# A change to a kernel

A Trainium2 kernel in raw Bass. Each change is traced through the code before it is run; then its result is given, and at the end why.

## The inputs

From the reference program:

~~~python
kernel_name = 'mk_decoder_preln_d1_seqx_r8_5bb291'
~~~

The reference program's inputs, by name, type and shape:

~~~text
x: float32 [8, 256, 128]
ctx_1024: float32 [8, 256, 128]
L0_attn_norm_w: float32 [128]
L0_attn_Wq: float32 [128, 1024]
L0_attn_Wkv: float32 [128, 2048]
L0_attn_Wout: float32 [1024, 128]
L0_attn_Wg: float32 [128, 16]
L0_ffn_Wg: float32 [128, 12]
L0_ffn_Wup: float32 [12, 128, 512]
L0_ffn_bup: float32 [12, 512]
L0_ffn_Wdown: float32 [12, 512, 128]
L0_ffn_bdown: float32 [12, 128]
~~~

## The kernel

This version passes the check below. Parts that the changes do not touch are left out, as marked.

~~~python
from contextlib import ExitStack
import numpy as np
import concourse.bass as bass
from concourse import mybir
F32 = mybir.dt.float32
F32R = mybir.dt.float32r
BF16 = mybir.dt.bfloat16
I32 = mybir.dt.int32
ALU = mybir.AluOpType
ACT = mybir.ActivationFunctionType
AX = mybir.AxisListType
P = 128
B, S, D = 8, 256, 128
T = S // P
NT = B * T
H, DH = 16, 64
PAIRS = H // 2
BLOCKS = 3
RH, RD = 16, 8
HALF = RH * RD * RD // 2
E, HID, TOPK = 12, 512, 3
HC = HID // P
N = B * S
SLOTS = 256
HALVES = SLOTS // P
TILES = (N * TOPK + E * (SLOTS - 1)) // SLOTS
EARLY = -(-((B - 2) * S * TOPK - E * (SLOTS - 1)) // SLOTS)
LATE = TILES - EARLY
DEPTH = 6
ROUNDS = -(-LATE // DEPTH)
CAP = N + SLOTS
PAD = S + SLOTS
ROWS = E * CAP + SLOTS
ROW = D + 2
SKIP = 1 << 20
FOUT = 4
SCALE = DH ** -0.5
# ... lines 38 to 44 left out
def retention_tables():
# ... lines 46 to 55 left out
    for s, g in ((scale, decay), (1.0 / scale, 1.0 / decay)):
        for f, w in ((np.cos(angle), np.ones(RD)), (np.sin(angle), sign)):
            t = np.repeat(f.astype(np.float64) * s, 2, axis=1) * w
            out.append((g[:, :, None] * t[:, None, :]).reshape(S, RH * RD))
    return np.stack(out).reshape(4, T, P, D).transpose(2, 0, 1, 3).astype(np.float32).copy()
def bc(ap, dim, n):
    shape = list(ap.shape)
    return ap.unsqueeze(dim).broadcast_to(shape[:dim] + [n] + shape[dim:])
def decoder(nc, x, ctx, norm_w, wq, wkv, wout, wg, f_wg, f_wup, f_bup, f_wdown, f_bdown, tables, out):
    with ExitStack() as stack:
        def sb(name, shape, dt=F32):
            return stack.enter_context(nc.sbuf_tensor(name, shape, dt))
        def bank(name):
            return stack.enter_context(nc.psum_tensor(name, [P, 512], F32))
        def sem(name):
            return stack.enter_context(nc.semaphore(name))
        x_all = sb("x_all", [P, NT, D])
        wq_sb = sb("wq_sb", [P, H * DH])
        wkv_sb = sb("wkv_sb", [P, 2 * H * DH])
        wout_sb = sb("wout_sb", [P, PAIRS, D])
        wg_sb = sb("wg_sb", [P, H])
        fwg_sb = sb("fwg_sb", [P, E])
        normw_sb = sb("normw_sb", [P, 1])
# ... lines 79 to 88 stand in the diff
        xN_hi = sb("xN_hi", [P, S], F32R)
        xN_lo = sb("xN_lo", [P, S], F32R)
        qk = sb("qk", [P, 2, S])
        ident = sb("ident", [P, P])
        ident16 = sb("ident16", [P, P], BF16)
        mask16 = sb("mask16", [P, 2, P], BF16)
        tri = sb("tri", [P, P])
        ones = sb("ones", [P, P])
        tri_r = sb("tri_r", [P, P], F32R)
        ones_r = sb("ones_r", [P, P], F32R)
        st6 = sb("st6", [P, NT, 6])
        mv = sb("mv", [P, NT, 2])
        rs1 = sb("rs1", [P, NT])
        ms = sb("ms", [P, NT])
        nwt = sb("nwt", [P, NT])
        nwa = sb("nwa", [P, NT])
        nwy = sb("nwy", [P, NT])
        xrn = sb("xrn", [P, T, D])
        gexp = sb("gexp", [P, T, H])
        gate1 = sb("gate1", [P, T, H])
        gate = sb("gate", [P, T, H])
        v_sb = sb("v_sb", [P, T, H, DH])
        nmx = sb("nmx", [P, 2, 2, 2])
# ... lines 112 to 117 left out
        x1b = sb("x1b", [P, T, D])
        x2b = sb("x2b", [P, T, D])
# ... lines 120 to 123 left out
        xn2 = sb("xn2", [P, T, D])
        xc3 = sb("xc3", [P, T, D])
        xn3 = sb("xn3", [P, T, D])
        xn3T = sb("xn3T", [P, S])
        ctx_b = sb("ctx_b", [P, T, D])
        kq1 = sb("kq1", [P, T, D])
        kq2 = sb("kq2", [P, T, D])
        kt = sb("kt", [P, T, D])
        qt = sb("qt", [P, T, D])
        kv = sb("kv", [P, T, 2, HALF])
        sum4 = sb("sum4", [P, HALF // RD, 4])
        sum2 = sb("sum2", [P, HALF // RD, 2])
        prod = sb("prod", [P, 2, HALF])
        ret = sb("ret", [P, T, D])
# ... lines 138 to 156 left out
        same = sb("same", [P, T, TOPK, E])
        samew = sb("samew", [P, T, TOPK, E])
        slot_i = sb("slot_i", [P, T, TOPK], I32)
        result_row = sb("result_row", [P, T, TOPK], I32)
        packed = sb("packed", [P, T, TOPK, ROW])
        padding = sb("padding", [P, PAD // P, ROW])
        count = sb("count", [P, E])
        steps256 = sb("steps256", [P, N // SLOTS])
        more = sb("more", [P, E, N // SLOTS])
        tiles_of = sb("tiles_of", [P, E])
        upto = sb("upto", [P, E, E])
        uptot = sb("uptot", [P, E, E])
        ends = sb("ends", [P, E])
        tau = sb("tau", [P, ROUNDS * DEPTH])
        real = sb("real", [P, ROUNDS * DEPTH])
        held = sb("held", [P, DEPTH])
        landed = sb("landed", [P, DEPTH], I32)
        past = sb("past", [P, LATE, E])
        moved = sb("moved", [P, LATE, E])
        eid = sb("eid", [P, LATE])
        rows = sb("rows", [P, LATE])
        whole = sb("whole", [P, E])
        begun = sb("begun", [P, E])
        ahead = sb("ahead", [P, E])
        used = sb("used", [P, E])
        base = sb("base", [P, E + 1])
        jump = sb("jump", [P, E])
        tau256 = sb("tau256", [P, LATE])
# ... lines 185 to 205 stand in the diff
        kv_last = wkv_sb[:, :].rearrange("p (t a n) -> p t a n", t=T, a=2)
        spare = sb("spare", [P, 1])
        spare_p = sb("spare_p", [P, 3 + T * TOPK])
        sc = stack.enter_context(nc.psum_tensor("sc", [P, 3, 512], F32))
        zb = bank("zb")
        tb = [bank("tb_a"), bank("tb_b")]
        ob = bank("ob")
        xb = bank("xb")
        ffn_up = [[sc[:, 0, :], sc[:, 2, :]], tb]
        ffn_T = sc[:, 1, :]
        def state_bank(b, half):
            return ob if b == B - 1 and half else xb
        def ffn_out(n):
            return ob if n > 1 and n % 2 == 0 else zb
        FIRST, OTHERS = slice(0, P), slice(P, H * DH)
        LAST_CHAIN = 3
        def score_bank(w, h):
# ... lines 223 to 232 stand in the diff
        consts_v = sem("consts_v")
        tables_ready = sem("tables_ready")
        pe_bup, a_bup, a_wqk = sem("pe_bup"), sem("a_bup"), sem("a_wqk")
        stat1 = sem("stat1")
        pe_S, pe_T, pe_PV, pe_Z, pe_XT, pe_G, pe_V, pe_OUT, pe_RET, pe_XN, pe_LG = (
            sem(n) for n in ("pe_S", "pe_T", "pe_PV", "pe_Z", "pe_XT", "pe_G", "pe_V", "pe_OUT",
                             "pe_RET", "pe_XN", "pe_LG"))
        v_nm, v_split, v_xlo, v_rg, v_norm, v_V, v_x1, v_x2, v_xn2, v_ret, v_xc3, v_xn3, v_lg, v_dl, v_xrn, v_chain = (
            sem(n) for n in ("v_nm", "v_split", "v_xlo", "v_rg", "v_norm", "v_V", "v_x1", "v_x2", "v_xn2", "v_ret", "v_xc3", "v_xn3",
                             "v_lg", "v_dl", "v_xrn", "v_chain"))
        a_P, a_PA, a_qk, a_hi_wv, a_PT, a_V, a_xT, a_xN, a_ge, a_xn3T, a_el = (
            sem(n) for n in ("a_P", "a_PA", "a_qk", "a_hi_wv", "a_PT", "a_V", "a_xT", "a_xN", "a_ge", "a_xn3T", "a_el"))
        a_kv, v_kv = sem("a_kv"), sem("v_kv")
        p_kv, p_q, p_sum, p_ret, p_pack, p_keep, p_cell, p_chain = (
            sem(n) for n in ("p_kv", "p_q", "p_sum", "p_ret", "p_pack", "p_keep", "p_cell", "p_chain"))
        pe_CNT, v_hit, v_filled, v_slot, v_pad, v_first, v_plan, v_fin = (sem(n) for n in ("pe_CNT", "v_hit", "v_filled", "v_slot", "v_pad", "v_first", "v_plan", "v_fin"))
        f_row = sem("f_row")
        f_T, f_hi, f_w, f_xg, f_up, f_gelu, f_dn, f_y, f_out = (
            sem(n) for n in ("f_T", "f_hi", "f_w", "f_xg", "f_up", "f_gelu", "f_dn", "f_y", "f_out"))
        xs = nc.dram_tensor("tokens_by_expert", (ROWS, ROW), F32, kind="Internal").ap()
        ys = nc.dram_tensor("results_by_token", (TOPK * N, D), F32, kind="Internal").ap()
        def at(b, per, k):
            if isinstance(b, tuple):
# ... lines 256 to 259 left out
                eng.wait_ge(s, value)
        def back(b):
            return (b[0], b[1] - 1) if isinstance(b, tuple) else b - 1
        def after(b):
            return (b[0], b[1] + 1) if isinstance(b, tuple) else b + 1
        def tile_of(b, t):
            return (b[0] * T + (b[1] * T + t)) if isinstance(b, tuple) else b * T + t
        def lagged(cur, prev, s, lag):
            b = cur if s >= lag else prev
            if b is None:
                return None
            return b, (s - lag) % PAIRS
        block = stack.enter_context(nc.Block())
        @block.sync
        def _(sp):
            x_v = x.rearrange("b (t p) d -> p (b t) d", p=P)
            sp.dma_start(x_all[:, 0:T, :], x_v[:, 0:T, :]).then_inc(ld_x, 16)
            sp.dma_start(wkv_sb[:, 0:H * DH], wkv[:, 0:H * DH]).then_inc(ld_wk, 16)
            sp.dma_start(wkv_sb[:, H * DH:], wkv[:, H * DH:]).then_inc(ld_wv, 16)
            sp.dma_start(x_all[:, T:NT, :], x_v[:, T:NT, :]).then_inc(ld_xs, 16)
            sp.dma_start(tab[:, :, :, :], tables).then_inc(ld_tab, 16)
            sp.dma_start(ctx_b[:, :, :], ctx[0].rearrange("(t p) d -> p t d", p=P)).then_inc(ld_ctx, 16)
            sp.dma_start(wout_sb[:, :, :], wout.rearrange("(c p) d -> p c d", p=P)).then_inc(ld_wo, 16)
# ... lines 283 to 308 stand in the diff
            sp.wait_ge(v_pad, 1)
            with sp.Fori(0, E) as i:
                r = sp.value_load(pad_row[0:1, bass.ds(i, 1)], min_val=0, max_val=E * CAP - PAD)
                sp.dma_start(xs[bass.ds(r, PAD), :].rearrange("(a p) w -> p a w", p=P), padding[:, :, :]).then_inc(padded, 16)
            for n in range(DEPTH, EARLY):
                load(n, first_plan, n)
            sp.wait_ge(v_plan, 1)
            for n in range(EARLY, TILES):
                load(n, plan, n - EARLY)
            sp.wait_ge(v_plan, 2)
            reached = [sp.value_load(landed[0:1, j:j + 1], min_val=HALVES * 16,
                                     max_val=len(range((EARLY + j) % DEPTH, TILES, DEPTH)) * HALVES * 16) for j in range(DEPTH)]
            for j in range(DEPTH):
                sp.wait_ge(scattered[(EARLY + j) % DEPTH], reached[j])
            y_v = ys.rearrange("(k n p) d -> p k n d", k=TOPK, p=P)
            for c in range(NT // FOUT):
                for k in range(TOPK):
                    n = slice(c * FOUT, (c + 1) * FOUT)
                    sp.dma_start(y3[c][:, k, :, :], y_v[:, k, n, :]).then_inc(ld_y[c], 16)
            out_v = out.rearrange("b (t p) d -> p (b t) d", p=P)
            for c in range(NT // FOUT):
                n = slice(c * FOUT, (c + 1) * FOUT)
                sp.wait_ge(f_out, c + 1)
                sp.dma_start(out_v[:, n, :], x_all[:, n, :]).then_inc(stored, 16)
            sp.wait_ge(stored, 16 * (NT // FOUT))
            for u in range(DEPTH):
                sp.wait_ge(scattered[u], len(range(u, TILES, DEPTH)) * HALVES * 16)
        @block.gpsimd
        def _(pool):
# ... lines 338 to 356 left out
            pool.iota(steps256[:, :], [[SLOTS, N // SLOTS]], base=0, channel_multiplier=0, **exact).then_inc(tables_ready, 1)
            pool.iota(tau256[:, :], [[SLOTS, LATE]], base=0, channel_multiplier=0, **exact).then_inc(tables_ready, 1)
            pool.iota(tau[:, :], [[1, ROUNDS * DEPTH]], base=0, channel_multiplier=0, **exact).then_inc(tables_ready, 1)
            pool.iota(result_row[:, :, :], [[P, T], [N, TOPK]], base=0, channel_multiplier=1).then_inc(tables_ready, 1)
            pool.memset(padding[:, :, 0:D], 0.0)
            pool.memset(padding[:, :, D + 1:ROW], 0.0).then_inc(tables_ready, 1)
            pool.iota(padding[:, :, D:D + 1].bitcast(I32), [[0, PAD // P], [0, 1]], base=SKIP, channel_multiplier=0).then_inc(tables_ready, 1)
# ... lines 364 to 366 left out
            pool.dma_start(xs[E * CAP:ROWS, :].rearrange("(a p) w -> p a w", p=P), padding[:, 0:SLOTS // P, :]).then_inc(dispatched, 16)
            pool.memset(spare_p[:, :], 0.0).then_inc(p_cell, 1)
            pool.wait_ge(ld_tab, 16)
# ... lines 370 to 372 left out
            def rotate(b, link0, src, dst, which):
# ... lines 374 to 381 left out
                return pool.tensor_tensor(dst[:, :, :], kq1[:, :, :], kq2[:, :, :], ALU.add)
            def keys(b, at_b, link0):
                pool.wait_ge(ld_ctx, at(b, 16, 16))
# ... lines 385 to 396 left out
            def retained(b, t):
                for half in range(2):
# ... lines 399 to 402 left out
                    pool.tensor_tensor(q4, pr[:, :, 0:4], pr[:, :, 4:8], ALU.add).then_inc(p_sum, 1)
                    pool.wait_ge(p_sum, at(b, 8, n + 1))
                    pool.tensor_tensor(q2, q4[:, :, 0:2], q4[:, :, 2:4], ALU.add).then_inc(p_sum, 1)
                    pool.wait_ge(p_sum, at(b, 8, n + 2))
                    pool.tensor_tensor(ret[:, t, half * 64:(half + 1) * 64], q2[:, :, 0], q2[:, :, 1], ALU.add).then_inc(p_ret, 1)
# ... lines 408 to 414 left out
            def pack(b):
                pool.wait_ge(v_xn3, at(b, 1, 1))
                wait(pool, dispatched, at(b, 16 * T * TOPK, 16))
                carry(0)
                for t in range(T):
                    ins = pool.tensor_copy(packed[:, t, :, 0:D], bc(xn3[:, t, :], 1, TOPK))
                ins.then_inc(p_pack, 1)
            def send(b, n):
                t, k = divmod(n, TOPK)
                pool.indirect_dma_start(
                    out=xs, out_offset=bass.IndirectOffsetOnAxis(ap=slot_i[:, t, k:k + 1], axis=0),
# ... lines 426 to 432 left out
            def dispatch(b):
                begin(b)
                for n in range(T * TOPK):
                    send(b, n)
            def keep(b):
                pool.wait_ge(v_x2, at(b, 1, 1))
                carry(2)
                pool.tensor_copy(x_all[:, bass.ds(tile_of(b, 0), T), :], x2b[:, :, :]).then_inc(p_keep, 1)
# ... lines 441 to 476 left out
            def scatter(n):
# ... lines 478 to 481 left out
                for a in range(HALVES):
                    pool.indirect_dma_start(
                        out=ys, out_offset=bass.IndirectOffsetOnAxis(ap=row_i[:, u, a:a + 1], axis=0),
                        in_=y_sb[:, u, a, :], in_offset=None,
                        bounds_check=TOPK * N - 1, oob_is_err=False).then_inc(scattered[u], 16)
# ... lines 487 to 502 left out
        def _(act):
            act.dma_start(wq_sb[:, :], wq).then_inc(ld_wq, 16)
            act.dma_start(normw_sb[:, :], norm_w.rearrange("(p a) -> p a", a=1)).then_inc(ld_n, 16)
            act.dma_start(wg_sb[:, :], wg).then_inc(ld_g, 16)
            def high_q(c):
                act.activation(wqk_hi[:, 0, c], wq_sb[:, c], ACT.Copy, scale=SCALE).then_inc(a_wqk, 1)
            def high_k(c):
                act.activation(wqk_hi[:, 1, c], wkv_sb[:, c], ACT.Copy).then_inc(a_wqk, 1)
            def xT_out(b):
                act.wait_ge(pe_XT, at(b, 1, 1))
                act.activation(xN[:, :], zb[:, S:2 * S], ACT.Copy, scale=normw_sb[:, 0:1])
                act.activation(xN_hi[:, :], zb[:, S:2 * S], ACT.Copy, scale=normw_sb[:, 0:1]).then_inc(a_xN, 1)
            def next_x(b):
                act.wait_ge(v_xlo, at(b, 1, 1))
                if b != 0:
                    act.wait_ge(pe_Z, at(back(b), PAIRS, PAIRS))
                act.activation(xT_hi[:, :], xN_hi[:, :], ACT.Copy)
                act.activation(xT_lo[:, :], xN_lo[:, :], ACT.Copy).then_inc(a_xT, 1)
            def qk_out(b, s):
                act.wait_ge(pe_Z, at(b, PAIRS, s + 1))
                act.activation(qk[:, :, :].rearrange("p h j -> p (h j)"), zb[:, :], ACT.Copy).then_inc(a_qk, 1)
            def probs(b, s):
                act.wait_ge(v_nm, at(b, PAIRS, s + 1))
                w = s % 2
                for h in (1, 0):
                    k, n = score_bank(w, h), score_place(w, h)
                    act.activation(p_sb[:, w, h, 0:P], sc[:, k, S:S + P], ACT.Exp, bias=nmx[:, w, 0, n:n + 1],
                                   accum_out=total[:, w, 0, h:h + 1])
                    act.activation(p_sb[:, w, h, P:3 * P], sc[:, k, 0:S], ACT.Exp, bias=nmx[:, w, 1, n:n + 1],
                                   accum_out=total[:, w, 1, h:h + 1]).then_inc(a_PA if h else a_P, 1)
            def pT_out(b, s):
                act.wait_ge(pe_T, at(b, PAIRS, s + 1))
                wait(act, v_norm, at(b, PAIRS, s - 1))
                for h in range(2):
                    ins = act.activation(pT[:, s % 2, h, :], tb[h][:, :], ACT.Copy)
                ins.then_inc(a_PT, 1)
            def v_out(b, n, src, t, half):
                act.wait_ge(pe_V, at(b, 4, n))
                act.activation(v_sb[:, t, half * 8:half * 8 + 8, 0:DH], src[:, :].rearrange("p (h d) -> p h d", h=8), ACT.Copy).then_inc(a_V, 1)
            def kv_high(b, t):
                act.wait_ge(p_kv, at(b, T, t + 1))
                act.activation(kv_hi[:, t, :, :], kv[:, t, :, :], ACT.Copy).then_inc(a_kv, 1)
            def step(cur, prev, nxt, s):
# ... lines 546 to 554 left out
                if prev is not None and s == 7:
                    act.wait_ge(pe_XN, at(prev, 1, 1))
                    act.activation(xn3T[:, :], xb[:, 0:S], ACT.Copy).then_inc(a_xn3T, 1)
                if cur is not None:
                    if s == 7 and nxt is not None:
                        next_x(nxt)
                    if s == 0:
                        act.wait_ge(pe_G, at(cur, 1, 1))
                        act.activation(gexp[:, :, :].rearrange("p t h -> p (t h)"), xb[:, 32:32 + T * H], ACT.Exp, scale=-1.0).then_inc(a_ge, 1)
# ... lines 564 to 576 left out
            act.wait_ge(ld_wq, 16)
            high_q(FIRST)
            act.wait_ge(ld_wk, 16)
            high_k(FIRST)
            act.wait_ge(ld_n, 16)
            xT_out(0)
            high_q(OTHERS)
            high_k(OTHERS)
            qk_out(0, 0)
            next_x(0)
            act.wait_ge(ld_wv, 16)
            act.activation(wv_hi[:, :], wkv_sb[:, H * DH:], ACT.Copy).then_inc(a_hi_wv, 1)
            for s in range(PAIRS):
                if s == 4:
                    act.wait_ge(pe_bup, 1)
                    act.activation(bup_sb[:, :, :].rearrange("p e c -> p (e c)"), xb[:, 0:E * HC], ACT.Copy).then_inc(a_bup, 1)
                    act.wait_ge(consts, 5)
                    act.wait_ge(consts_v, 1)
                    act.activation(tri_r[:, :], tri[:, :], ACT.Copy)
                    act.activation(ones_r[:, :], ones[:, :], ACT.Copy)
                step(0, None, 1, s)
            with act.Fori(0, B - 2) as i:
                for s in range(PAIRS):
# ... lines 600 to 621 stand in the diff
            def tile(n):
                if n + 1 < TILES:
# ... lines 624 to 630 stand in the diff
            for n in range(LAST_CHAIN):
                tile(n)
            act.wait_ge(pe_XN, B)
            act.activation(xn3T[:, :], xb[:, 0:S], ACT.Copy).then_inc(a_xn3T, 1)
            act.wait_ge(v_dl, B)
            act.activation(el[:, :, :], dl[:, :, :], ACT.Exp).then_inc(a_el, 1)
            for n in range(LAST_CHAIN, TILES):
                tile(n)
        @block.tensor
        def _(pe):
            pe.wait_ge(consts, 1)
            def x_T(b):
                pe.wait_ge(v_xrn, at(b, 1, 1))
                for t in range(T):
                    ins = pe.transpose(zb[:, S + t * P:S + (t + 1) * P], xrn[:, t, :], ident[:, :])
                ins.then_inc(pe_XT, 1)
            def split_product(o, lhs, rhs, last):
                for n, (l, m) in enumerate(((0, 0), (0, 1), (1, 0))):
                    ins = pe.matmul(o, lhs[l], rhs[m], start=(n == 0), stop=(last and n == 2), skip_group_check=True)
                return ins
            def qk_of(b, s, nxt):
                if s == 0:
                    pe.wait_ge(v_xlo, at(b, 1, 1))
# ... lines 654 to 663 left out
                for n in range(2):
                    ins = split_product(zb[:, n * S:(n + 1) * S], (wqk_hi[:, n, c], wqk_lo[:, n, c]),
                                        (xT_hi[:, :], xT_lo[:, :]) if s else (xN_hi[:, :], xN_lo[:, :]), True)
                ins.then_inc(pe_Z, 1)
            def scores(b, s):
# ... lines 669 to 673 left out
                for h in range(2):
                    if h:
                        wait(pe, a_PA, at(b, PAIRS, s))
                    pe.matmul(sc[:, score_bank(w, h), P:P + S].rearrange("p (a j) -> p a j", a=2), ident16[:, :],
                              mask16[:, :, :], start=True, stop=False, skip_group_check=True)
                pe.wait_ge(a_qk, at(b, PAIRS, s + 1))
                for t, o, n in ((1, 0, S), (0, S, P)):
                    for h in range(2):
                        r = slice(h * DH, (h + 1) * DH)
                        ins = pe.matmul(sc[:, score_bank(w, h), o:o + n], qk[r, 0, t * P:(t + 1) * P], qk[r, 1, 0:n],
                                        start=False, stop=(t == 0), skip_group_check=True)
# ... lines 685 to 700 left out
            def weigh(b, s):
# ... lines 702 to 706 left out
                for t in range(T):
                    for h in range(2):
                        ins = pe.matmul(ob[h * DH:(h + 1) * DH, t * P:S], v_sb[:, t, 2 * s + h, :],
                                        pT[:, s % 2, h, t * S:(2 + t) * P], start=(t == 0), stop=(t == 1), skip_group_check=True)
                ins.then_inc(pe_PV, 1)
            def expert_biases():
                pe.wait_ge(ld_wo, 48)
                pe.wait_ge(a_V, 1)
                pe.transpose(xb[:, 0:E * HC], bup_rows[:, :], ident[0:E * HC, 0:E * HC]).then_inc(pe_bup, 1)
            def gates(b, older):
                if older is not None:
                    pe.wait_ge(v_lg, at(older, 1, 1))
                else:
                    pe.wait_ge(ld_g, 16)
                for t in range(T):
                    ins = pe.matmul(xb[:, 32 + t * H:32 + (t + 1) * H], xN[:, t * P:(t + 1) * P], wg_sb[:, :], start=True, stop=True)
                ins.then_inc(pe_G, 1)
            def values(b, prev):
                if b == 0:
                    pe.wait_ge(v_split, 5)
                plan = ((zb, 1, 1), (xb, 0, 0), (tb[0], 0, 1), (tb[1], 1, 0))
                for n, (dst, t, half) in enumerate(plan):
# ... lines 729 to 737 left out
                    split_product(dst[:, :], (xT_hi[:, c], xT_lo[:, c]), (wv_hi[:, k], wv_lo[:, k]), True).then_inc(pe_V, 1)
            def project(cur, b, pairs):
# ... lines 740 to 745 left out
                for s in pairs:
                    for t in range(T):
                        ins = pe.matmul(xb[:, t * P:(t + 1) * P], oT[:, s, t, :], wout_sb[:, s, :],
                                        start=(t == 0 and s == 0), stop=(s == PAIRS - 1), skip_group_check=True)
                return ins
            def state(b, t, half):
# ... lines 752 to 768 left out
                parts = [(tri_r, m, t) for m in (kv_hi, kv_lo)] + [(ones_r, m, 0) for m in (kv_hi, kv_lo) if t]
# ... lines 770 to 817 left out
                    x_T(nxt)
                if cur is not None:
                    if s == 1:
                        values(cur, prev)
                if prev is None and s == 3:
                    expert_biases()
                if prev is not None:
                    if s in (4, 5):
                        state(prev, s - 4, 1)
                if older is not None:
                    counts(cur, older)
            def batch(cur, prev, nxt):
                for s in range(1, PAIRS):
                    step(cur, prev, nxt, None, s)
                step(nxt, cur, None, prev, 0)
            x_T(0)
            qk_of(0, 0, None)
            step(0, None, 1, None, 0)
            batch(0, None, 1)
            with pe.Fori(0, B - 2) as i:
                batch((i, 1), (i, 0), (i, 2))
            for s in range(1, PAIRS):
# ... lines 840 to 846 stand in the diff
                ins.then_inc(f_T, 1)
            def up(n):
                pe.wait_ge(f_xg, n + 1)
                wait(pe, f_gelu, 2 * (n - 1))
                for k in range(HC):
                    c = slice(k * P, (k + 1) * P)
                    ins = split_product(ffn_up[n % 2][k // 2][:, (k % 2) * SLOTS:(k % 2 + 1) * SLOTS],
                                        (wup_hi[:, n % 2, c], wup_lo[:, n % 2, c]),
                                        (xgT_hi[:, n % 2, :], xgT_lo[:, n % 2, :]), True)
# ... lines 856 to 871 stand in the diff
            weigh(b, PAIRS - 2)
            counts(None, b - 1)
            weigh(b, PAIRS - 1)
            turn_tokens(1)
            project(None, b, range(PAIRS)).then_inc(pe_OUT, 1)
            up(0)
            state(b, 0, 0)
            state(b, 0, 1)
            turn_tokens(2)
            down(0)
            up(1)
            state(b, 1, 0)
            state(b, 1, 1)
            turn_tokens(3)
            down(1)
            up(2)
            ffn_in(b)
            logits(b)
            down(2)
            counts(None, b)
            for n in range(LAST_CHAIN, TILES):
                if n + 1 < TILES:
# ... lines 894 to 899 left out
        def _(dve):
# ... lines 901 to 903 left out
            dve.memset(pick[:, :, TOPK:MAX8], NEG).then_inc(consts_v, 1)
# ... lines 905 to 907 left out
            def rsqrt(link, out_, val, n):
                y, a, t = nwy[:, 0:n], nwa[:, 0:n], nwt[:, 0:n]
                link(dve.tensor_single_scalar(t.bitcast(I32), val.bitcast(I32), 1, ALU.logical_shift_right))
                link(dve.tensor_scalar(y.bitcast(I32), t.bitcast(I32), -1.0, MAGIC, ALU.mult, ALU.add))
                for k in range(3):
                    link(dve.scalar_tensor_tensor(a, y, -0.5, y, ALU.mult, ALU.mult))
                    link(dve.scalar_tensor_tensor(t, a, 1.0, val, ALU.mult, ALU.mult))
                    link(dve.scalar_tensor_tensor(y if k < 2 else out_, t, 1.5, y, ALU.add, ALU.mult))
# ... lines 916 to 928 left out
            def first_scale(a, z):
                link1(dve.tensor_scalar(ms[:, a:z], mv[:, a:z, 1], 1.0 + RMS_EPS, LN_EPS * RMS_EPS, ALU.mult, ALU.add))
                rsqrt(link1, rs1[:, a:z], ms[:, a:z], z - a)
            dve.wait_ge(ld_x, 16)
# ... lines 933 to 945 left out
            def norm_in(b):
                wait(dve, pe_XT, at(b, 1, 0))
                for t in range(T):
                    n = tile_of(b, t)
                    ins = dve.tensor_scalar(xrn[:, t, :], x_all[:, bass.ds(n, 1), :].rearrange("p a d -> p (a d)"),
                                            mv[:, bass.ds(n, 1), 0], rs1[:, bass.ds(n, 1)], ALU.subtract, ALU.mult)
# ... lines 952 to 957 left out
            def x_low(b):
                dve.wait_ge(a_xN, at(b, 1, 1))
                dve.tensor_tensor(xN_lo[:, :], xN[:, :], xN_hi[:, :], ALU.subtract).then_inc(v_xlo, 1)
            def ratio(b, s, link):
                if s == 0:
                    dve.wait_ge(a_ge, at(b, 1, 1))
                    link(dve.tensor_scalar(gate1[:, :, :], gexp[:, :, :], 1.0, None, ALU.add))
# ... lines 965 to 967 left out
                dve.tensor_tensor(rg[:, s % 2, :, :].rearrange("p t (h d) -> p t h d", h=2), bc(rr[:, :, :], 3, DH),
                                  bc(gate[:, :, 2 * s:2 * s + 2], 3, DH), ALU.mult).then_inc(v_rg, 1)
# ... lines 970 to 973 left out
            def v_out(b, n, src, t, half):
                dve.wait_ge(pe_V, at(b, 4, n))
                dve.tensor_copy(v_sb[:, t, half * 8:half * 8 + 8, 0:DH], src[:, :].rearrange("p (h d) -> p h d", h=8)).then_inc(v_V, 1)
            def centre(link, src, dst):
# ... lines 978 to 983 left out
                for t in range(T):
                    ins = dve.tensor_scalar(dst[:, t, :], src[:, t, :], bmv[:, t, 0:1], None, ALU.subtract)
                return ins
            def deviation(link, dst):
                link(dve.tensor_scalar(dst[:, :], bmv[:, :, 1], LN_EPS, None, ALU.add))
                rsqrt(link, dst[:, :], dst[:, :], T)
            def first_residual(b, link):
                dve.wait_ge(pe_OUT, at(b, 1, 1))
                ins = dve.tensor_tensor(x1b[:, :, :], x_all[:, bass.ds(tile_of(b, 0), T), :],
                                        xb[:, 0:S].rearrange("p (t d) -> p t d", t=T), ALU.add)
# ... lines 994 to 996 left out
            def kv_low(b, t):
                dve.wait_ge(a_kv, at(b, T, t + 1))
                dve.tensor_tensor(kv_lo[:, t, :, :], kv[:, t, :, :], kv_hi[:, t, :, :], ALU.subtract).then_inc(v_kv, 1)
# ... lines 1000 to 1010 left out
            def add_state(t, half, link):
                link(dve.tensor_reduce(ret[:, t, half * 64:(half + 1) * 64], prod[:, half, :].rearrange("p (n d) -> p n d", d=RD), AX.X, ALU.add))
            def second_residual(b, link):
                dve.wait_ge(p_ret, at(b, 4, 4 if b != B - 1 else 2))
                for t in range(T):
                    ins = dve.scalar_tensor_tensor(x2b[:, t, :], ret[:, t, :], brs[:, t:t + 1], x1b[:, t, :], ALU.mult, ALU.add)
# ... lines 1017 to 1023 left out
            def route_a(b, link):
# ... lines 1025 to 1032 left out
                dve.tensor_tensor(dl[:, :, :], lg[:, :, 0:E], bc(top[:, :, 0], 2, E), ALU.subtract).then_inc(v_dl, 1)
            def choose(link):
                link(dve.tensor_copy(pick[:, :, 0:TOPK], top[:, :, 0:TOPK]), carry=True)
# ... lines 1036 to 1040 left out
            def route_b(b, link):
                dve.wait_ge(pe_CNT, at(b, 1, 1))
                link(dve.tensor_tensor(place[:, :, :], xb[:, 64:64 + T * E].rearrange("p (t e) -> p t e", t=T),
                                       bc(filled[:, :], 1, T), ALU.add))
                dve.tensor_tensor(slot1[:, :, :], place[:, :, :], hit[:, :, :], ALU.mult)
                dve.tensor_tensor(filled[:, :], filled[:, :], xb[:, 64 + T * E:64 + 3 * E], ALU.add).then_inc(v_filled, 1)
                dve.wait_ge(a_el, at(b, 1, 1))
                link(dve.tensor_tensor(hw[:, :, :], hit[:, :, :], el[:, :, :], ALU.mult))
                link(dve.tensor_reduce(es[:, :], hw[:, :, :], AX.X, ALU.add))
                link(dve.reciprocal(er[:, :], es[:, :]))
                dve.tensor_tensor(cwb[:, :, :], hw[:, :, :], bc(er[:, :], 2, E), ALU.mult)
            def route_c(b, link):
# ... lines 1053 to 1056 left out
                wait(dve, dispatched, at(b, 16 * T * TOPK, 16))
                link(ins)
                dve.tensor_scalar(slot_i[:, :, :], last3[:, :, 0:TOPK], -1.0, None, ALU.add)
                link(dve.tensor_tensor(same[:, :, :, :], bc(slot1[:, :, :], 2, TOPK), bc(last3[:, :, 0:TOPK], 3, E), ALU.is_equal))
                dve.tensor_copy(packed[:, :, :, D].bitcast(I32), result_row[:, :, :])
                link(dve.tensor_tensor(samew[:, :, :, :], same[:, :, :, :], bc(cwb[:, :, :], 2, TOPK), ALU.mult))
                dve.tensor_reduce(packed[:, :, :, D + 1], samew[:, :, :, :], AX.X, ALU.add).then_inc(v_slot, 1)
                link(dve.tensor_scalar(result_row[:, :, :], result_row[:, :, :], float(S), None, ALU.add))
# ... lines 1065 to 1115 left out
            def low_q(c):
                dve.scalar_tensor_tensor(wqk_lo[:, 0, c], wq_sb[:, c], SCALE, wqk_hi[:, 0, c], ALU.mult, ALU.subtract).then_inc(v_split, 1)
            def low_k(c):
                dve.tensor_tensor(wqk_lo[:, 1, c], wkv_sb[:, c], wqk_hi[:, 1, c], ALU.subtract).then_inc(v_split, 1)
# ... lines 1120 to 1131 left out
            dve.tensor_tensor(wv_lo[:, :], wkv_sb[:, H * DH:], wv_hi[:, :], ALU.subtract).then_inc(v_split, 1)
            dve.wait_ge(ld_xs, 16)
# ... lines 1134 to 1145 left out
            M = N // SLOTS
            def tile_ends(link, todo):
                link(dve.tensor_tensor(uptot[:, :, :], upto[:, :, :], bc(todo, 1, E), ALU.mult))
                link(dve.tensor_reduce(ends[:, :], uptot[:, :, :], AX.X, ALU.add))
            def tile_rows(link, total, n, table):
                link(dve.tensor_tensor(begun[:, :], total, ends[:, :], ALU.subtract))
                link(dve.scalar_tensor_tensor(base[:, 0:E], begun[:, :], float(SLOTS), region[:, :], ALU.mult, ALU.add))
                link(dve.tensor_tensor(jump[:, :], base[:, 1:E + 1], base[:, 0:E], ALU.subtract))
                link(dve.tensor_tensor(past[:, 0:n, :], bc(ends[:, :], 1, n), bc(tau[:, 0:n], 2, E), ALU.is_le))
                link(dve.tensor_tensor(moved[:, 0:n, :], past[:, 0:n, :], bc(jump[:, :], 1, n), ALU.mult))
                dve.tensor_reduce(eid[:, 0:n], past[:, 0:n, :], AX.X, ALU.add)
                link(dve.tensor_reduce(rows[:, 0:n], moved[:, 0:n, :], AX.X, ALU.add))
                dve.tensor_scalar(table[:, 1, :], eid[:, 0:n], float(E - 1), None, ALU.min)
                link(dve.tensor_tensor(rows[:, 0:n], rows[:, 0:n], tau256[:, 0:n], ALU.add))
                return dve.tensor_scalar(table[:, 0, :], rows[:, 0:n], base[:, 0:1], float(E * CAP), ALU.add, ALU.min)
            def early_plan(part, link):
                if part == 0:
                    link(dve.scalar_tensor_tensor(count[:, :], filled[:, :], float(1 - SLOTS), region[:, :], ALU.add, ALU.subtract))
                    link(dve.tensor_tensor(more[:, :, :], bc(count[:, :], 2, M), bc(steps256[:, :], 1, E), ALU.is_gt))
                    link(dve.tensor_reduce(whole[:, :], more[:, :, :], AX.X, ALU.add))
                if part == 1:
                    tile_ends(link, whole[:, :])
                    link(dve.tensor_tensor(ahead[:, :], ends[:, :], whole[:, :], ALU.subtract))
                    link(dve.tensor_scalar(ahead[:, :], ahead[:, :], -1.0, float(EARLY), ALU.mult, ALU.add))
                    link(dve.scalar_tensor_tensor(used[:, :], ahead[:, :], 0.0, whole[:, :], ALU.max, ALU.min))
                if part == 2:
                    tile_rows(link, whole[:, :], EARLY, first_plan).then_inc(v_first, 1)
            def late_plan(link):
                link(dve.tensor_tensor(count[:, :], filled[:, :], region[:, :], ALU.subtract))
                link(dve.tensor_tensor(more[:, :, :], bc(count[:, :], 2, M), bc(steps256[:, :], 1, E), ALU.is_gt))
                link(dve.tensor_reduce(whole[:, :], more[:, :, :], AX.X, ALU.add))
                link(dve.tensor_tensor(tiles_of[:, :], whole[:, :], used[:, :], ALU.subtract))
                tile_ends(link, tiles_of[:, :])
                tile_rows(link, whole[:, :], LATE, plan).then_inc(v_plan, 1)
            def tiles_held(link):
                link(dve.tensor_scalar(real[:, :], tau[:, :], ends[:, E - 1:E], None, ALU.is_lt))
                link(dve.tensor_reduce(held[:, :], real[:, :].rearrange("p (g u) -> p u g", u=DEPTH), AX.X, ALU.add))
                done = [len(range((EARLY + j) % DEPTH, EARLY, DEPTH)) for j in range(DEPTH)]
# ... lines 1184 to 1208 stand in the diff
            b = B - 1
            link = chain()
            for s in range(2, PAIRS):
                step(b, b - 1, None, None, s, link)
                if s < 5:
                    early_plan(s - 2, link)
            for s in range(2):
                step(None, b, None, b - 1, s, link)
            dve.wait_ge(v_filled, B)
            dve.tensor_copy(pad_row[:, :], filled[:, :]).then_inc(v_pad, 1)
            first_residual(b, link)
            tokens(1)
            deviation(link, brs)
            read_state(b, 0, 0)
            read_state(b, 0, 1)
            tokens(2)
            results(0)
            for half in range(2):
                read_state(b, 1, half)
                dve.wait_ge(v_ret, at(b, 4, half + 3))
                add_state(1, half, link)
            second_residual(b, link)
            tokens(3)
# ... lines 1232 to 1241 left out
            for n in range(LAST_CHAIN, TILES):
# ... lines 1243 to 1246 left out
                if n == EARLY:
# ... lines 1248 to 1255 left out
            for c in range(NT // FOUT):
                dve.wait_ge(ld_y[c], 16 * TOPK)
                n = slice(c * FOUT, (c + 1) * FOUT)
                for k in range(TOPK):
                    ins = dve.tensor_tensor(x_all[:, n, :], x_all[:, n, :], y3[c][:, k, :, :], ALU.add)
                    if k < TOPK - 1:
# ... lines 1262 to 1265 left out
def kernel(**inputs):
# ... lines 1267 to 1273 left out
    for name, a in arrays.items():
        args.append(nc.dram_tensor(name, a.shape, mybir.dt.from_np(a.dtype), kind="ExternalInput").ap())
    args.append(nc.dram_tensor("out_0", (B, S, D), F32, kind="ExternalOutput").ap())
# ... lines 1277 to 1279 left out
~~~

## The check

Each version is built for the chip and then run in the instruction-level simulator with its race detector on. The run must end, and the outputs must be finite and agree with the reference within bounds. A version can fail by a data race, a semaphore race, a deadlock, NaN or inf, wrong values, a read of memory that it has not written, or a refusal by the build. The simulator fills memory that was never written with NaN and refuses most reads of bytes that still belong to an earlier tile. The race detector takes semaphore waits and drains, with what follows from them, as order. Queue order serves between TensorE's matmuls and transposes, except in the row-tile case below; on another engine it does not order a compute instruction's write after an earlier compute instruction's read, whatever the distance. It also counts as data races, when nothing orders them, two engines on one PSUM bank and 32-partition quadrant, reads included; two matmuls from different row tiles of one tiling mode into one bank and quadrant; and two Pool instructions in which different Q7 cores both read or both write the same 16 partitions, the cores being counted from each operand's start partition. A wait on an engine's compute instruction covers its earlier compute instructions. Most reads of SBUF or PSUM bytes last written under another tensor's name are refused, padding included.

## Change 1, to the kernel above

~~~diff
--- before.py
+++ after.py
@@ -79,10 +79,6 @@
         tab = sb("tab", [P, 4, T, D])
         bup_sb = sb("bup_sb", [P, E, HC])
         bup_rows = sb("bup_rows", [E * HC, P])
-        wqk_hi = sb("wqk_hi", [P, 2, H * DH], F32R)
-        wqk_lo = sb("wqk_lo", [P, 2, H * DH], F32R)
-        wv_hi = sb("wv_hi", [P, H * DH], F32R)
-        wv_lo = sb("wv_lo", [P, H * DH], F32R)
         xT_hi = sb("xT_hi", [P, S], F32R)
         xT_lo = sb("xT_lo", [P, S], F32R)
         xN = sb("xN", [P, S])
@@ -185,21 +181,26 @@
         first_plan = sb("first_plan", [P, 2, EARLY], I32)
         plan = sb("plan", [P, 2, LATE], I32)
         pad_row = sb("pad_row", [P, E], I32)
-        wup_sb = sb("wup_sb", [P, DEPTH, HID])
-        wdn_sb = sb("wdn_sb", [P, DEPTH, HC, D])
+        wup_all = sb("wup_all", [P, E, HID])
+        wdn_all = sb("wdn_all", [P, E, HC, D])
         row_i = sb("row_i", [P, DEPTH, HALVES], I32)
         weight = sb("weight", [P, DEPTH, HALVES])
         bdn_sb = sb("bdn_sb", [P, E, D])
-        xg = sb("xg", [P, DEPTH, HALVES, ROW])
+        with ExitStack() as first:
+            def early(name, shape):
+                return first.enter_context(nc.sbuf_tensor(name, shape, F32R))
+            kv_hi, kv_lo = early("kv_hi", [P, T, 2, HALF]), early("kv_lo", [P, T, 2, HALF])
+            wv_hi, wv_lo = early("wv_hi", [P, H * DH]), early("wv_lo", [P, H * DH])
+            wqk_hi, wqk_lo = early("wqk_hi", [P, 2, H * DH]), early("wqk_lo", [P, 2, H * DH])
+        hT = sb("hT", [P, 2, HC, SLOTS])
+        y_in = sb("y_in", [P, TOPK * FOUT * D])
+        y_sb = sb("y_sb", [P, DEPTH, HALVES, D])
         wup_hi = sb("wup_hi", [P, 2, HID], F32R)
         wup_lo = sb("wup_lo", [P, 2, HID], F32R)
         xgT_hi = sb("xgT_hi", [P, 2, SLOTS], F32R)
         xgT_lo = sb("xgT_lo", [P, 2, SLOTS], F32R)
-        with nc.sbuf_tensor("kv_hi", [P, T, 2, HALF], F32R) as kv_hi, nc.sbuf_tensor("kv_lo", [P, T, 2, HALF], F32R) as kv_lo:
-            pass
-        hT = sb("hT", [P, 2, HC, SLOTS])
-        y_in = sb("y_in", [P, TOPK * FOUT * D])
-        y_sb = sb("y_sb", [P, DEPTH, HALVES, D])
+        xg = sb("xg", [P, DEPTH, HALVES, ROW])
+        sb("rest_of_early", [P, 512])
         y3 = [a[:, 0:TOPK * FOUT * D].rearrange("p (k n d) -> p k n d", k=TOPK, n=FOUT) for a in (
             wkv_sb, y_in,
             p_sb[:, :, :, :].rearrange("p a h k -> p (a h k)"), pT[:, :, :, :].rearrange("p a h k -> p (a h k)"))]
@@ -223,10 +224,9 @@
             return 1 if h else 2 * w
         def score_place(w, h):
             return score_bank(w, h) - w
-        ld_x, ld_xs, ld_wq, ld_wk, ld_wv, ld_wo, ld_n, ld_g, ld_tab, ld_bd, ld_ctx, stored = (
-            sem(n) for n in ("ld_x", "ld_xs", "ld_wq", "ld_wk", "ld_wv", "ld_wo", "ld_n", "ld_g", "ld_tab", "ld_bd", "ld_ctx", "stored"))
+        ld_x, ld_xs, ld_wq, ld_wk, ld_wv, ld_wo, ld_n, ld_g, ld_tab, ld_bd, ld_ctx, ld_up, ld_dn, stored = (
+            sem(n) for n in ("ld_x", "ld_xs", "ld_wq", "ld_wk", "ld_wv", "ld_wo", "ld_n", "ld_g", "ld_tab", "ld_bd", "ld_ctx", "ld_up", "ld_dn", "stored"))
         ld_e = [sem(f"ld_e{u}") for u in range(DEPTH)]
-        ld_d = [sem(f"ld_d{u}") for u in range(DEPTH)]
         scattered = [sem(f"scattered{u}") for u in range(DEPTH)]
         dispatched, padded, ld_y = sem("dispatched"), sem("padded"), [sem(f"ld_y{c}") for c in range(NT // FOUT)]
         consts = sem("consts")
@@ -283,26 +283,24 @@
             sp.dma_start(fwg_sb[:, :], f_wg).then_inc(ld_wo, 16)
             sp.dma_start(bup_rows[:, :], f_bup.rearrange("e (c p) -> (e c) p", p=P)).then_inc(ld_wo, 16)
             sp.dma_start(bdn_sb[:, :, :], f_bdown.rearrange("(a e) d -> a e d", a=1).broadcast_to([P, E, D])).then_inc(ld_bd, 16)
+            sp.dma_start(wup_all[:, :, :], f_wup.rearrange("e d n -> d e n")).then_inc(ld_up, 16)
+            for e in range(E):
+                sp.dma_start(wdn_all[:, e, :, :], f_wdown[e].rearrange("(c p) d -> p c d", p=P)).then_inc(ld_dn, 16)
             ctx_v = ctx.rearrange("b (t p) d -> b p t d", p=P)
             with sp.Fori(0, B - 1) as i:
                 sp.wait_ge(p_kv, at((i, 1), T, 0))
                 sp.dma_start(ctx_b[:, :, :], ctx_v[bass.ds(i + 1, 1)].rearrange("a p t d -> p (a t) d")).then_inc(ld_ctx, 16)
-            dn_v = f_wdown.rearrange("e (c p) d -> e p c d", p=P)
             def load(n, table, k):
                 u = n % DEPTH
                 if n >= DEPTH:
                     sp.wait_ge(f_row, n - DEPTH + 1)
                 r = sp.value_load(table[0:1, 0, k:k + 1], min_val=0, max_val=E * CAP)
-                e = sp.value_load(table[0:1, 1, k:k + 1], min_val=0, max_val=E - 1)
-                sp.dma_start(wup_sb[:, u, :], f_wup[bass.ds(e, 1)].rearrange("a p n -> p (a n)")).then_inc(ld_e[u], 16)
                 if n == 0:
+                    sp.wait_ge(pe_Z, B * PAIRS)
                     sp.wait_ge(dispatched, (1 + (B - 2) * T * TOPK) * 16)
                 if n == EARLY:
                     sp.wait_ge(dispatched, (1 + B * T * TOPK) * 16)
                 sp.dma_start(xg[:, u, :, :], xs[bass.ds(r, SLOTS), :].rearrange("(a p) w -> p a w", p=P)).then_inc(ld_e[u], 16)
-                if n >= DEPTH:
-                    sp.wait_ge(f_dn, n - DEPTH + 1)
-                sp.dma_start(wdn_sb[:, u, :, :], dn_v[bass.ds(e, 1)].rearrange("a p c d -> p (a c) d")).then_inc(ld_d[u], 16)
             sp.wait_ge(v_first, 1)
             for n in range(DEPTH):
                 load(n, first_plan, n)
@@ -600,22 +598,24 @@
                     step((i, 1), (i, 0), (i, 2), s)
             for s in range(PAIRS):
                 step(B - 1, B - 2, None, s)
+            expert = {}
             def gelu(n):
-                if n == EARLY:
-                    act.wait_ge(v_plan, 1)
-                table, k = (first_plan, n) if n < EARLY else (plan, n - EARLY)
-                x = act.value_load(table[0:1, 1, k:k + 1], min_val=0, max_val=E - 1)
                 for j in range(2):
                     act.wait_ge(f_up, 2 * n + j + 1)
                     for m in range(2):
                         c = 2 * j + m
                         ins = act.activation(hT[:, n % 2, c, :], ffn_up[n % 2][j][:, m * SLOTS:(m + 1) * SLOTS],
-                                             ACT.Gelu, bias=bup_sb[:, bass.ds(x, 1), c:c + 1].rearrange("p a c -> p (a c)"))
+                                             ACT.Gelu, bias=bup_sb[:, bass.ds(expert[n], 1), c:c + 1].rearrange("p a c -> p (a c)"))
                     ins.then_inc(f_gelu, 1)
             def up_high(n):
-                u = n % DEPTH
-                act.wait_ge(ld_e[u], (n // DEPTH + 1) * 32)
-                act.activation(wup_hi[:, n % 2, :], wup_sb[:, u, :], ACT.Copy).then_inc(f_w, 1)
+                if n == 0:
+                    act.wait_ge(v_first, 1)
+                    act.wait_ge(ld_up, 16)
+                if n == EARLY:
+                    act.wait_ge(v_plan, 1)
+                table, k = (first_plan, n) if n < EARLY else (plan, n - EARLY)
+                expert[n] = act.value_load(table[0:1, 1, k:k + 1], min_val=0, max_val=E - 1)
+                act.activation(wup_hi[:, n % 2, :], wup_all[:, bass.ds(expert[n], 1), :].rearrange("p a n -> p (a n)"), ACT.Copy).then_inc(f_w, 1)
             def tokens_high(n):
                 act.wait_ge(f_T, n + 1)
                 act.activation(xgT_hi[:, n % 2, :], ffn_T[:, 0:SLOTS], ACT.Copy).then_inc(f_hi, 1)
@@ -624,7 +624,6 @@
                     up_high(n + 1)
                     tokens_high(n + 1)
                 gelu(n)
-            act.wait_ge(v_first, 1)
             up_high(0)
             tokens_high(0)
             pT_out(B - 1, PAIRS - 1)
@@ -840,7 +839,7 @@
                 step(B - 1, B - 2, None, None, s)
             def turn_tokens(n):
                 u = n % DEPTH
-                pe.wait_ge(ld_e[u], (n // DEPTH + 1) * 32)
+                pe.wait_ge(ld_e[u], (n // DEPTH + 1) * 16)
                 wait(pe, f_xg, n)
                 for a in range(HALVES):
                     ins = pe.transpose(ffn_T[:, a * P:(a + 1) * P], xg[:, u, a, 0:D], ident[:, :])
@@ -856,16 +855,22 @@
                     if k % 2:
                         ins.then_inc(f_up, 1)
             def down(n):
-                u = n % DEPTH
+                if n == 0:
+                    pe.wait_ge(v_first, 1)
+                    pe.wait_ge(ld_dn, E * 16)
+                if n == EARLY:
+                    pe.wait_ge(v_plan, 1)
+                table, j = (first_plan, n) if n < EARLY else (plan, n - EARLY)
+                e = pe.value_load(table[0:1, 1, j:j + 1], min_val=0, max_val=E - 1)
                 pe.wait_ge(f_gelu, 2 * (n + 1))
                 wait(pe, f_y, n if n == 1 else n - 1)
                 if n == 2:
                     pe.wait_ge(v_ret, B * 4)
-                pe.wait_ge(ld_d[u], (n // DEPTH + 1) * 16)
-                for a in range(HALVES):
-                    for k in range(HC):
+                for k in range(HC):
+                    for a in range(HALVES):
                         ins = pe.matmul(ffn_out(n)[:, a * D:(a + 1) * D], hT[:, n % 2, k, a * P:(a + 1) * P],
-                                        wdn_sb[:, u, k, :], start=(k == 0), stop=(k == HC - 1))
+                                        wdn_all[:, bass.ds(e, 1), k, :].rearrange("p a d -> p (a d)"),
+                                        start=(k == 0 and a == 0), stop=(k == HC - 1), skip_group_check=True)
                 ins.then_inc(f_dn, 1)
             b = B - 1
             turn(b, PAIRS - 1)
@@ -1184,25 +1189,30 @@
                 for j, n in enumerate(done):
                     ins = dve.tensor_scalar(landed[:, j:j + 1], held[:, j:j + 1], float(n), float(HALVES * 16), ALU.add, ALU.mult)
                 ins.then_inc(v_plan, 1)
+            expert = {}
             def tokens(n):
                 u = n % DEPTH
                 dve.wait_ge(f_hi, n + 1)
                 dve.tensor_tensor(xgT_lo[:, n % 2, :], ffn_T[:, 0:SLOTS], xgT_hi[:, n % 2, :], ALU.subtract)
+                if n == 0:
+                    dve.wait_ge(v_first, 1)
+                if n == EARLY:
+                    dve.wait_ge(v_plan, 1)
+                table, k = (first_plan, n) if n < EARLY else (plan, n - EARLY)
+                expert[n] = dve.value_load(table[0:1, 1, k:k + 1], min_val=0, max_val=E - 1)
                 dve.wait_ge(f_w, n + 1)
-                dve.tensor_tensor(wup_lo[:, n % 2, :], wup_sb[:, u, :], wup_hi[:, n % 2, :], ALU.subtract).then_inc(f_xg, 1)
+                dve.tensor_tensor(wup_lo[:, n % 2, :], wup_all[:, bass.ds(expert[n], 1), :].rearrange("p a n -> p (a n)"), wup_hi[:, n % 2, :], ALU.subtract).then_inc(f_xg, 1)
                 if n >= DEPTH:
                     dve.wait_ge(scattered[u], n // DEPTH * 16 * HALVES)
                 dve.tensor_copy(row_i[:, u, :], xg[:, u, :, D].bitcast(I32))
                 dve.tensor_copy(weight[:, u, :], xg[:, u, :, D + 1]).then_inc(f_row, 1)
             def results(n):
                 u = n % DEPTH
-                table, k = (first_plan, n) if n < EARLY else (plan, n - EARLY)
                 if n == 0:
                     dve.wait_ge(ld_bd, 16)
-                x = dve.value_load(table[0:1, 1, k:k + 1], min_val=0, max_val=E - 1)
                 dve.wait_ge(f_dn, n + 1)
                 link(dve.tensor_tensor(y_sb[:, u, :, :], ffn_out(n)[:, 0:HALVES * D].rearrange("p (a d) -> p a d", a=HALVES),
-                                  bdn_sb[:, bass.ds(x, 1), :].broadcast_to([P, HALVES, D]), ALU.add))
+                                  bdn_sb[:, bass.ds(expert[n], 1), :].broadcast_to([P, HALVES, D]), ALU.add))
                 for a in range(HALVES):
                     ins = dve.tensor_scalar(y_sb[:, u, a, :], y_sb[:, u, a, :], weight[:, u, a:a + 1], None, ALU.mult)
                 ins.then_inc(f_y, 1)
~~~

### Trace

1. The diff, hunk by hunk.
 - `wqk_hi/lo` and `wv_hi/lo` lose their private space.
 - `wup_sb` and `wdn_sb` (six slots each) become `wup_all` and `wdn_all`, which hold all 12 experts. Six early tensors share bytes with `hT` through `xg`, and a 512-word filler follows.
 - Semaphores: `ld_d[6]` goes; `ld_up` and `ld_dn` come.
 - SP: one `wup_all` DMA and twelve `wdn_all` DMAs early; `load` keeps only the `xg` DMA and gains a `pe_Z` wait.
 - ACT: `up_high` loads the expert number; `gelu` reuses it.
 - PE: the `ld_e` count becomes 16 per round; `down` loads the expert, swaps its loops and changes `start`.
 - DVE: `tokens` loads the expert; `results` reuses it.

2. Overlay in bytes per partition, from the region's start.
 - Early: `kv_hi` 0–8192, `kv_lo` 8192–16384, `wv_hi` 16384–20480, `wv_lo` 20480–24576, `wqk_hi` 24576–32768, `wqk_lo` 32768–40960.
 - Later: `hT` 0–8192, `y_in` 8192–14336, `y_sb` 14336–20480, `wup_hi` 20480–24576, `wup_lo` 24576–28672, `xgT_hi` 28672–30720, `xgT_lo` 30720–32768, `xg` 32768–39008 (6·2·130·4 = 6240), filler 39008–41056.
 - The filler ends beyond 40960, so `spare` and `spare_p` do not land on `wqk_lo`. `kv_hi/lo` meet `hT`, `y_in` and the head of `y_sb` exactly as in the passing version.

3. Space. The expert tables add 2·24576 − 2·12288 = 24576 B. The early weights leave 24576 B. `hT` through `xg` took 39008 B before, not all of it shared; with the filler they now take 41056 B. The net is +2048 B; the total cannot be formed from the printed lines, and the growth is small.

4. Can `xg` land on `wqk_lo` while PE still reads it? `load(0)` has `sp.wait_ge(pe_Z, B * PAIRS)`, that is 64. Each `qk_of` ends in one `pe_Z` increment, so 64 is the last of 8·8. A wait on an engine's compute instruction covers its earlier compute instructions. Loads 1 and up follow on the same sequencer. Could that wait stall the ring? `qk_of(B-1, 7)` needs `ctx_b`-fed work at most from the SP loop, which stands earlier, and nothing from `load`. It closes.

5. `wup_hi` over `wv_lo`. `up_high(0)` follows all of ACT's steps for B−1. There `qk_out` waits `pe_Z` up to 64 and `probs` waits `v_nm` up to 64, which rests on scores issued after `values(B-1)` at `s == 1`. The last `wv_lo` read therefore precedes the write.

6. `wup_lo`, `xgT_hi` and `xgT_lo` over `wqk_hi`. `tokens_high(0)` waits `f_T`, which comes from a PE transpose needing `ld_e[0]`, itself after `pe_Z` 64. The DVE write of `xgT_lo` waits `f_hi`. The `wup_lo` write waits `f_w` as well. All three are ordered after the last `qk_of`.

7. `y_sb[:, 2..5]` over `wv_hi`: `results(n)` waits `f_dn`, far behind `values(B-1)` in PE order. Every new tensor is fully written before it is read: `xg` by a 130-word row DMA, `wup_hi` and `wup_lo` slots by whole 512-column writes, `xgT` by 256 columns. No stale name is read.

8. Expert tables. `f_wup` "e d n -> d e n" gives [128, 12, 512]; `f_wdown[e]` gives [128, 4, 128]. ACT waits `ld_up` 16, and DVE gets it through `f_w`. PE waits `ld_dn` 12·16 = 192, the full sum. The Trainium skill's DMA page warns that in-flight DMAs sharing a semaphore make intermediate counts meaningless; only the total is waited on here.

9. Slot reuse. The `f_dn` and `ld_d` waits went with a buffer that is no longer overwritten. `xg[u]` is reused at load(6) after `f_row` 1. That increment follows DVE's copies and, through `f_hi` and `f_T`, PE's transposes. `ld_e[u]` now gets 16 per load: n = 0 waits 16, n = 6 waits 32, n = 34 waits 96, and each next load follows `f_row`, so no mixing.

10. Plan waits. EARLY = ceil(1548/256) = 7, LATE = 28. ACT waits `v_plan` in `up_high(7)`, one tile earlier than `gelu(7)`. Does that deadlock? Before, `up_high(7)` waited for `ld_e[1]`, whose load sat behind SP's `v_plan` wait, so the dependence existed at the same place. DVE's own wait in `tokens(7)` precedes a wait on `f_w` 8 with the same origin. PE's `down(7)` comes after `turn_tokens(7)`, also behind it. `v_first` is incremented in early plan part 2, and the old `up_high(0)` already needed it. No new cycle.

11. Register reads of the tables. PE waits `v_first` or `v_plan` before its `value_load`; ACT and DVE do likewise, in queue order for later n. The row-1 write precedes the incrementing row-0 write on DVE, so it is covered. `expert` retains up to 35 values on ACT and DVE; SP formerly loaded 70 table values. Whether a retained value pins a register is not shown, so no fault can rest on it.

12. `down`'s accumulation. Columns 0:128 and 128:256 of one bank now interleave over k. Only k = 0, a = 0 has `start`. The Trainium skill's PSUM page says `first_mm` clears the bits of the whole 2 KiB bank on the quadrants written, and that a flagless matmul overwrites where a bit is clear. So a = 1, k = 0 overwrites its disjoint columns, sets bits, and k = 1..3 add on both halves. Two `start`s would have wiped the first half, and that is avoided. `zb` and `ob` have no other open group: `down(2)` waits `v_ret` 32 for `ob`. Both operands stay F32, and the moving slice is [128, 128].

13. `wup_hi` slot reuse: `up_high(n+1)` overwrites the slot of n−1. `gelu(n-1)` had waited `f_up` 2n, so `up(n-1)` is complete, and through `f_xg` DVE's read too. The lost load wait did not carry this order.

14. The end: `y3` loads stay behind SP's scattered waits and `f_row` 29 from `load(34)`. `y_in` lies only on `kv_lo`, read before `down(1)`, so dropping the `f_dn` waits exposes nothing.

15. Weighing. No step leaves an unordered access. The riskiest is the `xg` DMA over `wqk_lo`, closed by `sp.wait_ge(pe_Z, B * PAIRS)`. What remains is builder matters: 2 KiB of space, and PE's register load and register-held operand. The forecast is a pass.

Verdict before the run: it passes the check (chance of passing: 80 in 100).

### Result

The version passed the check. It also gave the right result on a Trainium2 chip.

## Why change 1 passed

A near version read memory that it had not written, or went out of bounds:

~~~text
RuntimeError: Attempt to read data for sbuf tensor kv_lo (id: 134) accessed memory that's potentially conflicting with
  - spare (line 67, 
~~~

From that version to this one:

~~~diff
--- before.py
+++ after.py
@@ -187,18 +187,19 @@
         weight = sb("weight", [P, DEPTH, HALVES])
         bdn_sb = sb("bdn_sb", [P, E, D])
-        with nc.sbuf_tensor("wv_hi", [P, H * DH], F32R) as wv_hi, nc.sbuf_tensor("wv_lo", [P, H * DH], F32R) as wv_lo:
-            pass
+        with ExitStack() as first:
+            def early(name, shape):
+                return first.enter_context(nc.sbuf_tensor(name, shape, F32R))
+            kv_hi, kv_lo = early("kv_hi", [P, T, 2, HALF]), early("kv_lo", [P, T, 2, HALF])
+            wv_hi, wv_lo = early("wv_hi", [P, H * DH]), early("wv_lo", [P, H * DH])
+            wqk_hi, wqk_lo = early("wqk_hi", [P, 2, H * DH]), early("wqk_lo", [P, 2, H * DH])
+        hT = sb("hT", [P, 2, HC, SLOTS])
+        y_in = sb("y_in", [P, TOPK * FOUT * D])
+        y_sb = sb("y_sb", [P, DEPTH, HALVES, D])
         wup_hi = sb("wup_hi", [P, 2, HID], F32R)
         wup_lo = sb("wup_lo", [P, 2, HID], F32R)
-        with nc.sbuf_tensor("wqk_hi", [P, 2, H * DH], F32R) as wqk_hi, nc.sbuf_tensor("wqk_lo", [P, 2, H * DH], F32R) as wqk_lo:
-            pass
-        xg = sb("xg", [P, DEPTH, HALVES, ROW])
         xgT_hi = sb("xgT_hi", [P, 2, SLOTS], F32R)
         xgT_lo = sb("xgT_lo", [P, 2, SLOTS], F32R)
-        y_sb = sb("y_sb", [P, DEPTH, HALVES, D])
-        with nc.sbuf_tensor("kv_hi", [P, T, 2, HALF], F32R) as kv_hi, nc.sbuf_tensor("kv_lo", [P, T, 2, HALF], F32R) as kv_lo:
-            pass
-        hT = sb("hT", [P, 2, HC, SLOTS])
-        y_in = sb("y_in", [P, TOPK * FOUT * D])
+        xg = sb("xg", [P, DEPTH, HALVES, ROW])
+        sb("rest_of_early", [P, 512])
         y3 = [a[:, 0:TOPK * FOUT * D].rearrange("p (k n d) -> p k n d", k=TOPK, n=FOUT) for a in (
             wkv_sb, y_in,
~~~

The easiest break lies in how the overlay ends. The six early tensors are allocated inside `with ExitStack() as first:` and released, so the later tensors reuse their bytes. Per partition the early ones take 40960 bytes. `hT` through `xg` take 39008, so without more the next names, `spare` and `spare_p`, would lie on the tail of `wqk_lo`. `sb("rest_of_early", [P, 512])` adds 2048 bytes and carries the region to 41056, past `wqk_lo`.

The near version shows that fault on another tensor. It released `kv_hi` and `kv_lo` (16384 bytes) and then placed only `hT` and `y_in` (14336) there. `spare` therefore fell inside the last 2048 bytes of `kv_lo`, the pair that the message names. In this version `y_sb` follows `y_in` and covers those bytes, as it did in the kernel before the change. The deciding rule, that most reads of bytes last written under another name are refused, is in the check's statement, and the message shows such a refusal.

The other risk is time: `xg` starts at 32768, exactly on `wqk_lo`. `sp.wait_ge(pe_Z, B * PAIRS)` holds the first `xg` load until 64 increments, the last of 8 batches times 8 pairs, so PE has finished with `wqk_lo`. A version without that wait was not run.

The trace in hindsight. The forecast was right. Step 2 decided it: it laid the two sets of tensors over each other in bytes and closed the `spare` question with the filler's end at 41056 against 40960, which is the near version's fault. Step 4 closed the timing risk of `xg`. Step 14's "read before `down(1)`" does not turn on whether the left-out lines of `state` read `kv_lo` or `kv_last` for the last batch: the last call, `state(b, 1, 1)`, stands before `down(1)` on PE. Steps 3 and 11 left space and register use open; the build's acceptance settles both.

To carry over. When released SBUF tensors are overlaid by later ones, add up both sets in bytes and see which name is allocated just past the shorter set; it must not fall on an early tensor that is still read. Then find, for each overlaid pair, the wait that puts the last early read before the first later write.
